# A change to a kernel

A Trainium2 kernel in Tile for eight cores. Each change is traced through the code before it is run; then its result is given, and at the end why.

## The inputs

From the reference program:

~~~python
kernel_name = 'mk_xattn_ffn_d1_seqx_r8_f92dd9'
~~~

The reference program's inputs, by name, type and shape, before any split over the cores:

~~~text
x: bfloat16 [64, 64, 128]
ctx_1024: bfloat16 [64, 64, 128]
L0_xattn_Wq: bfloat16 [128, 128]
L0_xattn_bq: bfloat16 [128]
L0_xattn_Wk: bfloat16 [128, 128]
L0_xattn_bk: bfloat16 [128]
L0_xattn_Wv: bfloat16 [128, 128]
L0_xattn_bv: bfloat16 [128]
L0_xattn_Wo: bfloat16 [128, 128]
L0_xattn_bo: bfloat16 [128]
L0_ffn_gate_w: bfloat16 [8, 128]
L0_ffn_W1: bfloat16 [8, 128, 128]
L0_ffn_b1: bfloat16 [8, 128]
L0_ffn_W2: bfloat16 [8, 128, 128]
L0_ffn_b2: bfloat16 [8, 128]
~~~

## The kernel

This version passes the check below.

~~~python
import numpy as np
from concourse import bass, mybir
from concourse.libnrt import (
    PhysicalAddress,
    get_dma_mask_from_physical,
    logical_to_physical_core_id,
)
CH = ("core_a", "core_b", "hbm")
BF = mybir.dt.bfloat16
F32 = mybir.dt.float32
I32 = mybir.dt.int32
ALU = mybir.AluOpType
ACT = mybir.ActivationFunctionType
AX = mybir.AxisListType
ENG = mybir.EngineType
CAP = 640.0
EPS = 1e-5
SC = float(1.0 / np.sqrt(np.float32(8.0)))
QMAX = 10.0
KMAX = 17.0
def input_shard_spec():
    return {"x": (CH, None, None), "ctx_1024": (CH, None, None)}
def _consts():
    p = np.arange(128)
    cols = [
        ((p % 32) // 8)[:, None] == np.arange(4)[None, :],
        (p // 8)[:, None] == np.arange(16)[None, :],
        ((p // 8)[:, None] == np.arange(16)[None, :]) * (KMAX / QMAX) ** 2,
        ((p % 32) // 2)[:, None] == np.arange(2)[None, :],
        np.eye(128) - 1.0 / 128,
        (p % 32 % 2)[:, None] == (p // 64)[None, :],
    ]
    return np.ascontiguousarray(np.concatenate([np.asarray(c, np.float32) for c in cols], axis=1))
def kernel(tc, ins, outs):
    nc = tc.nc
    table = _consts()
    ctab = nc.inline_tensor(table.astype(mybir.dt.np(BF)), name="ctab")
    with (
        tc.sbuf_pool(name="sb", bufs=1) as sb,
        tc.psum_pool(name="ps", bufs=1) as ps,
    ):
        with tc.manual_schedule(engines={ENG.PE, ENG.Activation, ENG.DVE, ENG.SP}):
            body(tc, sb, ps, ins, outs[0], ctab, table.shape[1])
def body(tc, sb, ps, ins, out, ctab, ncols):
    nc = tc.nc
    T = lambda shape, dt, name: sb.tile(shape, dt, name=name)
    S2 = lambda name: ps.tile([128, 2, 512], F32, name=name, tag="s", bufs=2)
    M = lambda shape, dt, name: ps.tile(shape, dt, name=name, tag="m", bufs=3)
    P = lambda shape, dt, name: ps.tile(shape, dt, name=name, tag="p", bufs=1)
    xt = T([128, 2, 2, 128], BF, "xt")
    ct = T([128, 2, 2, 128], BF, "ct")
    cst = T([128, ncols], BF, "cst")
    wn = T([128, 4, 128], BF, "wn")
    rows = T([128, 3, 128], BF, "rows")
    brow = T([128, 136], BF, "brow")
    gn = T([8, 128], BF, "gn")
    w1 = T([128, 8, 128], BF, "w1")
    w2 = T([128, 8, 128], BF, "w2")
    b1r = T([8, 128], BF, "b1r")
    b2r = T([8, 128], BF, "b2r")
    ones = T([128, 256], BF, "ones")
    ident = T([128, 128], BF, "ident")
    vmp = T([128, 8, 16, 9], BF, "vmp")
    thr = T([1, 9], F32, "thr")
    mhalf = T([128, 4], F32, "mhalf")
    exw = T([128, 2], F32, "exw")
    idg = T([128, 136], BF, "idg")
    nc.vector.memset(mhalf[:], -0.5)
    nc.vector.memset(ones[:], 1.0)
    nc.vector.memset(rows[:], 0.0)
    nc.gpsimd.memset(brow[:], 0.0)
    nc.vector.memset(vmp[:], 0.0)
    for b in range(2):
        nc.vector.memset(vmp[64 * b : 64 * b + 64, :, b::2, 8:9], 1.0)
    nc.gpsimd.memset(ident[:], 0.0)
    nc.gpsimd.affine_select(
        out=ident[:], in_=ident[:], compare_op=ALU.not_equal, fill=1.0, base=0, pattern=[[-1, 128]], channel_multiplier=1
    )
    nc.gpsimd.dma_start(out=rows[0:1, 2, :], in_=ins["L0_xattn_bv"][:].unsqueeze(0))
    nc.gpsimd.dma_start(out=brow[0:1, 0:128], in_=ins["L0_xattn_bo"][:].unsqueeze(0))
    nc.gpsimd.memset(thr[:, 0:8], CAP + 0.5)
    nc.gpsimd.memset(thr[:, 8:9], 1023.5)
    tok = lambda a: a.rearrange("b s d -> (b s) d").rearrange("(u p i) d -> p u i d", p=128, i=2)
    row = lambda n: ins["L0_xattn_" + n][:].unsqueeze(0)
    nc.sync.dma_start(out=xt[:], in_=tok(ins["x"]))
    nc.scalar.dma_start(out=ct[:], in_=tok(ins["ctx_1024"]))
    nc.scalar.activation(out=exw[:, 0:1], in_=mhalf[:, 0:1], func=ACT.Exp)
    nc.sync.dma_start(out=wn[:, 1, :], in_=ins["L0_xattn_Wk"][:, :])
    nc.scalar.dma_start(out=wn[:, 0, :], in_=ins["L0_xattn_Wq"][:, :])
    nc.sync.dma_start(out=rows[0:1, 0, :], in_=row("bk"))
    nc.scalar.dma_start(out=wn[:, 2, :], in_=ins["L0_xattn_Wv"][:, :])
    nc.sync.dma_start(out=cst[:], in_=ctab[:, :])
    nc.sync.dma_start(out=rows[0:1, 1, :], in_=row("bq"))
    nc.sync.dma_start(out=wn[:, 3, :], in_=ins["L0_xattn_Wo"][:, :])
    nc.sync.dma_start(out=gn[:], in_=ins["L0_ffn_gate_w"][:, :])
    nc.sync.dma_start(out=w1[:], in_=ins["L0_ffn_W1"].rearrange("e h f -> h e f"))
    nc.sync.dma_start(out=w2[:], in_=ins["L0_ffn_W2"].rearrange("e f h -> f e h"))
    nc.sync.dma_start(out=b1r[:], in_=ins["L0_ffn_b1"][:, :])
    nc.sync.dma_start(out=b2r[:], in_=ins["L0_ffn_b2"][:, :])
    maskh = cst[:, 0:4]
    hm = [cst[:, 4:20], cst[:, 20:36]]
    maskj = cst[:, 36:38]
    cen = cst[:, 38:166]
    selh = cst[:, 166:294]
    def bmaj(t, u):
        return t[:].rearrange("d (u c i p) -> d u i c p", u=2, c=4, i=2)[:, u]
    half = lambda a: a.rearrange("d i (c p) -> d i c p", c=4)
    st = T([128, 4, 6], F32, "st")
    mv = T([128, 4, 2], F32, "mv")
    ve = T([128, 4], F32, "ve")
    rstd = T([128, 4], F32, "rstd")
    ctT = T([128, 512], BF, "ctT")
    wT = T([128, 2, 128], BF, "wT")
    wvo = T([128, 264], BF, "wvo")
    wvT, wox = wvo[:, 0:128], wvo[:, 128:264]
    kT = T([128, 512], BF, "kT")
    qT = T([128, 512], BF, "qT")
    kx = T([128, 8, 4, 64], BF, "kx")
    xn = T([128, 4, 128], BF, "xn")
    xnT = T([128, 512], BF, "xnT")
    lo, hi = slice(0, 256), slice(256, 512)
    xT = T([128, 4, 128], BF, "xT")
    bcol = T([128, 1], F32, "bcol")
    boc = T([128, 1], BF, "boc")
    gT = T([128, 8], BF, "gT")
    def stats(u):
        ts = (2 * u, 2 * u + 1)
        for t in ts:
            nc.vector.bn_stats(out=st[:, t, :], in_=xt[:, u, t % 2, :])
        for t in ts:
            nc.vector.bn_aggr(out=mv[:, t, :], in_=st[:, t, :])
        c = slice(2 * u, 2 * u + 2)
        nc.vector.tensor_scalar(out=ve[:, c], in0=mv[:, c, 1], scalar1=EPS, scalar2=None, op0=ALU.add)
        nc.gpsimd.tensor_tensor(out=rstd[:, c], in0=ve[:, c], in1=mhalf[:, c], op=ALU.pow)
    def norm(t):
        nc.vector.tensor_scalar(
            out=xn[:, t, :], in0=xt[:, t // 2, t % 2, :],
            scalar1=mv[:, t, 0:1], scalar2=rstd[:, t : t + 1], op0=ALU.subtract, op1=ALU.mult,
        )
    def maskk(u):
        for h in range(4):
            nc.vector.tensor_scalar(
                out=kx[:, 4 * u : 4 * u + 4, h, :],
                in0=kT[:, 256 * u : 256 * u + 256].rearrange("p (c k) -> p c k", c=4),
                scalar1=maskh[:, h : h + 1], scalar2=None, op0=ALU.mult,
            )
    def wtrans(k, dst):
        nc.tensor.transpose(dst, wn[:, k, :], ident[:])
    def bias(dst, k):
        nc.tensor.matmul(dst, lhsT=rows[:, k, :], rhs=ones[:], start=True, stop=False)
    def proj(dst, k, rhs):
        nc.tensor.matmul(dst, lhsT=wT[:, k, :], rhs=rhs, start=False, stop=True)
    stats(0)
    stats(1)
    bank = lambda t, n: t.bitcast(BF)[:, 0 : 128 * n].rearrange("p (t d) -> p t d", d=128)
    pw = P([128, 256], F32, "pw")
    for _ in range(6):
        nc.tensor.matmul(pw[:], lhsT=ones[:, 0:128], rhs=ones[:], start=True, stop=True)
    px = P([128, 4, 128], BF, "px")
    for t in range(4):
        nc.tensor.transpose(px[:, t, :], xt[:, t // 2, t % 2, :], ident[:])
    pc = bank(S2("s_c")[:, 0, :], 4)
    for t in range(4):
        nc.tensor.transpose(pc[:, t, :], ct[:, t // 2, t % 2, :], ident[:])
    s_w = S2("s_w")
    pwk, pwq, pwv = (bank(s_w[:, k, 128 * j : 128 * j + 128], n) for k, j, n in ((0, 0, 1), (0, 2, 1), (1, 0, 2)))
    nc.tensor.transpose(pwk[:, 0, :], wn[:, 1, :], ident[:])
    nc.scalar.copy(out=bmaj(ctT, 0), in_=half(pc[:, 0:2, :]))
    nc.scalar.copy(out=wT[:, 1, :], in_=pwk[:, 0, :])
    nc.scalar.copy(out=bmaj(ctT, 1), in_=half(pc[:, 2:4, :]))
    nc.scalar.copy(out=xT[:, 0:2, :], in_=px[:, 0:2, :])
    pk = [M([128, 256], F32, f"pk{u}") for u in range(2)]
    bias(pk[0][:], 0)
    bias(pk[1][:], 0)
    norm(0)
    norm(1)
    proj(pk[0][:], 1, ctT[:, lo])
    nc.scalar.copy(out=kT[:, lo], in_=pk[0][:])
    nc.tensor.transpose(pwq[:, 0, :], wn[:, 0, :], ident[:])
    nc.vector.tensor_copy(out=wT[:, 0, :], in_=pwq[:, 0, :])
    pn = [M([128, 2, 128], BF, "pn0")]
    for t in (0, 1):
        nc.tensor.transpose(pn[0][:, t, :], xn[:, t, :], ident[:])
    proj(pk[1][:], 1, ctT[:, hi])
    nc.scalar.copy(out=bmaj(xnT, 0), in_=half(pn[0][:]))
    nc.scalar.copy(out=kT[:, hi], in_=pk[1][:])
    norm(2)
    norm(3)
    maskk(0)
    pq = [M([128, 256], F32, "pq0")]
    bias(pq[0][:], 1)
    for k in range(2):
        nc.tensor.transpose(pwv[:, k, :], wn[:, 2 + k, :], ident[:])
    nc.scalar.copy(out=wvo[:, 0:256], in_=pwv.rearrange("p t d -> p (t d)"))
    proj(pq[0][:], 0, xnT[:, lo])
    nc.scalar.copy(out=qT[:, lo], in_=pq[0][:])
    pn.append(M([128, 2, 128], BF, "pn1"))
    for t in (2, 3):
        nc.tensor.transpose(pn[1][:, t - 2, :], xn[:, t, :], ident[:])
    nc.scalar.copy(out=bmaj(xnT, 1), in_=half(pn[1][:]))
    nc.scalar.copy(out=xT[:, 2:4, :], in_=px[:, 2:4, :])
    maskk(1)
    pt = [T([128, 4, 512], BF, f"pt{u}") for u in range(2)]
    def scoresT(u, tiles):
        for v in range(2):
            for b in range(2):
                for j in range(2):
                    for g, (s, k) in tiles.items():
                        r = slice(32 * g, 32 * g + 32)
                        n = 4 * u + 2 * v + b
                        o = 256 * v + 128 * b + 64 * j
                        nc.tensor.matmul(
                            s[:, k, o : o + 64],
                            lhsT=kx[r, n, 2 * j : 2 * j + 2, :].rearrange("p h k -> p (h k)"),
                            rhs=qT[r, 64 * n : 64 * n + 64], start=True, stop=True,
                        )
    def expo(dst, src):
        nc.scalar.activation(out=dst, in_=src, func=ACT.Exp, scale=SC)
    def expn(u, v, gp, s):
        c = slice(256 * v, 256 * v + 256)
        expo(pt[u][:, 2 * gp : 2 * gp + 2, c], s[:, :, c])
    def values(po, src, vm, gs):
        for g in gs:
            for j in range(2):
                for b in range(2):
                    o = 128 * b + 64 * j
                    h = 4 * g + 2 * j
                    nc.tensor.matmul(
                        po[64 * b : 64 * b + 64, h : h + 2, :].rearrange("p h d -> p (h d)"),
                        lhsT=src(g)[:, o : o + 64],
                        rhs=vm[:, b, h : h + 2, :].rearrange("p h d -> p (h d)"), start=True, stop=True,
                    )
    def scale(po, rec, on, h0, h1):
        h = slice(h0, h1)
        nc.vector.reciprocal(out=rec[:, h, :], in_=po[:, h, 8:9])
        nc.vector.tensor_tensor(
            out=on[:, h, :], in0=po[:, h, 0:8], in1=rec[:, h, :].to_broadcast([128, h1 - h0, 8]), op=ALU.mult
        )
    def transposed(on, pot):
        nc.tensor.transpose(pot, on[:].rearrange("p h d -> p (h d)"), ident[:])
    imaj = lambda a: a.rearrange("d (i b p) -> d b i p", i=2, b=2)
    bmj = lambda a: a.rearrange("d (b i p) -> d b i p", b=2, i=2)
    x1b = [T([128, 256], BF, f"x1b{u}") for u in range(2)]
    lg = T([128, 4, 8], F32, "lg")
    mx = T([128, 4, 8], F32, "mx")
    sel = T([128, 4, 8], BF, "sel")
    def residual(u, p1, r=slice(0, 128)):
        for i in range(2):
            nc.tensor.matmul(p1[r, i, :], lhsT=xT[:, 2 * u + i, r], rhs=idg[:], start=(i == 0), stop=False)
        nc.tensor.matmul(
            p1[r], lhsT=ones[:, r], rhs=brow[:].unsqueeze(1).to_broadcast([128, 2, 136]), start=False, stop=False
        )
    def project(n, p1, oT):
        r = slice(64 * (n % 2), 64 * (n % 2) + 64)
        for i in range(2):
            nc.tensor.matmul(p1[r, i, :], lhsT=oT[:, 64 * i : 64 * i + 64], rhs=wox, start=False, stop=(i == 1))
    def logits(n, p1):
        u, r = n // 2, slice(64 * (n % 2), 64 * (n % 2) + 64)
        nc.vector.tensor_copy(out=lg[r, 2 * u : 2 * u + 2, :], in_=p1[r, :, 128:136])
    def route(u):
        for i in range(2):
            nc.vector.max(out=mx[:, 2 * u + i, :], in_=lg[:, 2 * u + i, :])
        nc.vector.tensor_tensor(
            out=sel[:, 2 * u : 2 * u + 2, :], in0=lg[:, 2 * u : 2 * u + 2, :],
            in1=mx[:, 2 * u : 2 * u + 2, 1:2].to_broadcast([128, 2, 8]), op=ALU.is_ge,
        )
    cnt = T([1, 9], F32, "cnt")
    sq = [T([128, 512], BF, f"sq{k}") for k in range(2)]
    nmax = T([128, 1], F32, "nmax")
    okh = T([128, 1], BF, "okh")
    nc.gpsimd.tensor_tensor(out=sq[0][:], in0=kT[:], in1=kT[:], op=ALU.mult)
    def bound():
        pn2 = P([128, 2, 4, 16], F32, "pn2")
        for k in range(2):
            for t in range(4):
                nc.tensor.matmul(
                    pn2[:, k, t, :], lhsT=sq[k][:, 128 * t : 128 * t + 128], rhs=hm[k], start=True, stop=True
                )
        nc.vector.tensor_reduce(out=nmax[:], in_=pn2[:], axis=AX.XYZ, op=ALU.max)
        nc.vector.tensor_scalar(out=okh[:], in0=nmax[:], scalar1=KMAX * KMAX, scalar2=None, op0=ALU.is_le)
    rec = [T([128, 16, 1], F32, f"rec{n}") for n in range(4)]
    on = [T([128, 16, 8], BF, f"on{n}") for n in range(4)]
    oT = [T([128, 128], BF, f"oT{n}") for n in range(4)]
    pair = lambda n: vmp[:, 2 * n : 2 * n + 2]
    probs = lambda n: lambda g: pt[n // 2][:, g, 256 * (n % 2) : 256 * (n % 2) + 256]
    s0 = [S2("s00"), S2("s01")]
    scoresT(0, {g: (s0[g // 2], g % 2) for g in range(4)})
    pq.append(M([128, 256], F32, "pq1"))
    bias(pq[1][:], 1)
    proj(pq[1][:], 0, xnT[:, hi])
    nc.vector.tensor_copy(out=qT[:, hi], in_=pq[1][:])
    nc.gpsimd.tensor_copy(out=idg[:, 0:128], in_=ident[:])
    nc.gpsimd.tensor_tensor(out=sq[1][:], in0=qT[:], in1=qT[:], op=ALU.mult)
    pb = P([128, 2, 8], F32, "pb")
    nc.tensor.matmul(pb[:, 0, 0:1], lhsT=rows[:, 2, :], rhs=ones[:, 0:1], start=True, stop=True)
    nc.tensor.matmul(pb[:, 0, 1:2], lhsT=brow[:, 0:128], rhs=ones[:, 0:1], start=True, stop=True)
    nc.tensor.matmul(pb[:, 1, :], lhsT=gn[:], rhs=ident[0:8, 0:8], start=True, stop=True)
    nc.vector.tensor_copy(out=bcol[:], in_=pb[:, 0, 0:1])
    nc.vector.tensor_copy(out=boc[:], in_=pb[:, 0, 1:2])
    nc.vector.tensor_copy(out=gT[:], in_=pb[:, 1, :])
    pv = M([128, 8, 8, 8], F32, "pv")
    for p in range(2):
        for n in range(8):
            nc.tensor.matmul(
                pv[64 * p : 64 * p + 64, n], lhsT=ctT[:, 64 * n : 64 * n + 64],
                rhs=wvT.rearrange("e (j p d) -> e p j d", p=2, d=8)[:, p], start=True, stop=True,
            )
    def evac_v(p, copy):
        r = slice(64 * p, 64 * p + 64)
        copy(out=vmp[r, :, p::2, 0:8], in_=pv[r])
    pg2 = P([128, 8], F32, "pg2")
    nc.tensor.matmul(pg2[:], lhsT=cen, rhs=gT[:], start=True, stop=True)
    nc.vector.tensor_copy(out=idg[:, 128:136], in_=pg2[:])
    evac_v(0, nc.vector.tensor_copy)
    pg3 = P([128, 16], F32, "pg3")
    nc.tensor.matmul(pg3[:, 0:8], lhsT=wn[:, 3, :], rhs=idg[:, 128:136], start=True, stop=True)
    nc.tensor.matmul(pg3[0:1, 8:16], lhsT=boc[:], rhs=idg[:, 128:136], start=True, stop=True)
    evac_v(1, nc.vector.tensor_copy)
    nc.vector.tensor_copy(out=wox[:, 128:136], in_=pg3[:, 0:8])
    nc.vector.tensor_copy(out=brow[0:1, 128:136], in_=pg3[0:1, 8:16])
    acc, po = {}, {}
    def pairs(n):
        acc[n] = M([128, 512], F32, f"acc{n}")
        po[n] = acc[n][:, 0:144].rearrange("p (h d) -> p h d", d=9)
    pp = {}
    def biased(act, out, in_):
        if act:
            nc.scalar.activation(out=out, in_=in_, func=ACT.Identity, bias=bcol[:, 0:1])
        else:
            nc.vector.tensor_scalar(out=out, in0=in_, scalar1=bcol[:, 0:1], scalar2=None, op0=ALU.add)
    pots = {}
    def head(n):
        pot = pots[n % 2]
        transposed(on[n], pot)
        biased(n < 3, imaj(oT[n][:]), bmj(pot))
    def tail(n):
        u, r = n // 2, slice(64 * (n % 2), 64 * (n % 2) + 64)
        p1 = pp[n]
        project(n, p1, oT[n])
        xo = x1b[u][r, :].rearrange("p (i d) -> p i d", i=2)
        if n == 3:
            nc.scalar.copy(out=xo[:, 0, :], in_=p1[r, 0, 0:128])
            nc.vector.tensor_copy(out=xo[:, 1, :], in_=p1[r, 1, 0:128])
        else:
            nc.scalar.copy(out=xo, in_=p1[r, :, 0:128])
    expn(0, 0, 0, s0[0])
    expn(0, 0, 1, s0[1])
    expn(0, 1, 0, s0[0])
    expn(0, 1, 1, s0[1])
    s1 = [S2("s10"), S2("s11")]
    for gp in range(2):
        scoresT(1, {2 * gp + k: (s1[gp], k) for k in range(2)})
    for v in range(2):
        for gp in range(2):
            expn(1, v, gp, s1[gp])
    def av(n, gs):
        if 0 in gs:
            pairs(n)
        values(po[n], probs(n), pair(n), gs)
    def norm_o(n):
        scale(po[n], rec[n], on[n], 0, 16)
    av(0, range(4))
    norm_o(0)
    av(1, range(4))
    norm_o(1)
    pp[0] = pp[1] = P([128, 2, 136], F32, "p10")
    residual(0, pp[0])
    av(2, range(4))
    norm_o(2)
    pots[0] = S2("potA")[:, 0, 0:64].bitcast(BF)
    head(0)
    av(3, range(4))
    norm_o(3)
    pots[1] = M([128, 128], BF, "potB")[:]
    head(1)
    tail(0)
    head(2)
    pp[2] = S2("p12")[:, 0, 0:272].rearrange("p (i d) -> p i d", i=2)
    residual(1, pp[2], slice(0, 64))
    head(3)
    tail(1)
    pp[3] = M([128, 2, 136], F32, "p13")
    residual(1, pp[3], slice(64, 128))
    tail(2)
    logits(0, pp[0])
    logits(1, pp[1])
    tail(3)
    bound()
    logits(2, pp[2])
    logits(3, pp[3])
    route(0)
    route(1)
    every = [T([128, 8, 256], BF, f"every{u}") for u in range(2)]
    allc = T([1, 8, 9], F32, "allc")
    def counts(n=""):
        pcn = P([1, 9], F32, "pcn" + n)
        nc.tensor.matmul(pcn[:, 8:9], lhsT=okh[:], rhs=ones[:, 0:1], start=True, stop=True)
        for t in range(4):
            nc.tensor.matmul(pcn[:, 0:8], lhsT=ones[:, 0:1], rhs=sel[:, t, :], start=(t == 0), stop=(t == 3))
        nc.vector.tensor_copy(out=cnt[:], in_=pcn[:])
    counts()
    ov = out.rearrange("b s d -> (b s) d").rearrange("(r u p i) d -> u p r (i d)", r=8, u=2, i=2)
    with tc.collective(
        replica_groups=[list(range(8))], shared_outs=[every[0][:], every[1][:], allc[:]], sems=5
    ) as cc:
        for arm in tc.SwitchCoreId([ENG.Pool, ENG.SP], n=512):
            r = arm.logical % 8
            phys = lambda k: logical_to_physical_core_id(arm.logical - r + k, arm.node_id_4)
            tgt = PhysicalAddress.from_phys(phys(0), node_id=arm.node_id_4)
            mask = get_dma_mask_from_physical(int(arm) % 128, phys(0))
            sl = lambda n: slice(64 * (n % 2), 64 * (n % 2) + 64)
            if r != 0:
                for n in range(4):
                    cc.remote_dma(
                        every[n // 2][sl(n), r, :], x1b[n // 2][sl(n), :], remote_sem=cc.sems[n],
                        pid=tgt.pnc, routing_id=tgt.rid, dma_engine_mask=mask,
                    )
            if r == 0:
                tot = sum(bin(get_dma_mask_from_physical(phys(k), phys(0))).count("1") for k in range(1, 8))
                for n in range(4):
                    if n % 3 == 0:
                        nc.sync.dma_start(out=ov[n // 3, :, 0], in_=x1b[n // 3][:])
                    cc.wait_inc(cc.sems[n], tot, acquire=[every[n // 2][sl(n)]])
                    nc.sync.dma_start(out=ov[n // 2, sl(n), 1:8], in_=every[n // 2][sl(n), 1:8])
        inc = cc.remote_dma_broadcast_einops(allc[:], cnt[:], remote_sem=cc.sems[4], repeat="R p e -> S p R e")
        cc.wait_inc(cc.sems[4], inc, acquire=[allc[:]])
    tot9 = T([1, 9], F32, "tot9")
    code = T([1, 1], I32, "code")
    def total(src):
        nc.vector.tensor_reduce(out=tot9[:], in_=src.rearrange("p r e -> p e r"), axis=AX.X, op=ALU.add)
    total(allc[:])
    flag = T([1, 9], I32, "flag")
    nc.vector.tensor_tensor(out=flag[:], in0=tot9[:], in1=thr[:], op=ALU.is_lt)
    with nc.allow_low_precision(reason="small integers"):
        nc.vector.tensor_reduce(out=code[:], in_=flag[:], axis=AX.X, op=ALU.add)
    need = nc.values_load(
        code[:], min_val=0, max_val=9, skip_runtime_bounds_check_because="a sum of nine flags"
    )
    def guarded():
        qc = T([128, 128], BF, "g_q")
        kc = T([128, 2, 4, 64], BF, "g_k")
        vc = T([128, 2, 16, 9], BF, "g_v")
        mexp = T([128, 4, 32], BF, "g_mexp")
        mx2 = T([128, 2, 128], BF, "g_mx2")
        ptc = T([128, 4, 256], BF, "g_pt")
        grec = T([128, 16, 1], F32, "g_rec")
        gon = T([128, 16, 8], BF, "g_on")
        goT = T([128, 4, 128], BF, "g_oT")
        nc.vector.memset(mexp[:], 0.0)
        with tc.For_i(0, 4, 1) as n:
            nc.vector.tensor_copy(out=qc[:], in_=qT[:, bass.ds(n * 128, 128)])
            nc.vector.tensor_copy(out=kc[:], in_=kx[:, bass.ds(n * 2, 2)])
            nc.vector.tensor_copy(out=vc[:], in_=vmp[:, bass.ds(n * 2, 2)])
            for g in range(4):
                r = slice(32 * g, 32 * g + 32)
                s = M([128, 4, 64], F32, f"g_s{g}")
                for b in range(2):
                    nc.tensor.matmul(
                        s[64 * b : 64 * b + 64], lhsT=qc[r, 64 * b : 64 * b + 64], rhs=kc[r, b], start=True, stop=True
                    )
                nc.vector.tensor_reduce(out=mexp[:, g, 0:4], in_=s[:], axis=AX.X, op=ALU.max, negate=True)
            pm = M([128, 128], BF, "g_pm")
            nc.tensor.transpose(pm[:], mexp[:].rearrange("p g h -> p (g h)"), ident[:])
            for j in range(2):
                nc.vector.tensor_scalar(out=mx2[:, j, :], in0=pm[:], scalar1=maskj[:, j : j + 1], scalar2=None, op0=ALU.mult)
            po = P([128, 16, 9], F32, "g_po")
            for g in range(4):
                r = slice(32 * g, 32 * g + 32)
                s = M([128, 256], F32, f"g_st{g}")
                nc.tensor.matmul(
                    s[:], lhsT=selh[r, :], rhs=mx2[r].rearrange("p j (b q) -> p b j q", b=2), start=True, stop=False
                )
                for b in range(2):
                    for j in range(2):
                        o = 128 * b + 64 * j
                        nc.tensor.matmul(
                            s[:, o : o + 64], lhsT=kc[r, b, 2 * j : 2 * j + 2, :].rearrange("p h k -> p (h k)"),
                            rhs=qc[r, 64 * b : 64 * b + 64], start=False, stop=(b == 1 and j == 1),
                        )
                expo(ptc[:, g, :], s[:])
            values(po, lambda g: ptc[:, g, :], vc[:], range(4))
            scale(po, grec, gon, 0, 16)
            pt_ = M([128, 128], BF, "g_pot")
            transposed(gon, pt_[:])
            biased(False, goT[:, bass.ds(n, 1), :].rearrange("d n (i b p) -> d (n b) i p", i=2, b=2), bmj(pt_[:]))
        for u in range(2):
            p = P([128, 2, 136], F32, f"g_p1{u}")
            residual(u, p[:])
            for n in (2 * u, 2 * u + 1):
                project(n, p, goT[:, n, :])
            nc.vector.tensor_copy(out=x1b[u][:].rearrange("p (i d) -> p i d", i=2), in_=p[:, :, 0:128])
            for n in (2 * u, 2 * u + 1):
                logits(n, p)
        route(0)
        route(1)
        counts("g")
        again = T([1, 8, 9], F32, "g_allc")
        with tc.collective(replica_groups=[list(range(8))], shared_outs=[again[:]], sems=1) as cc:
            inc = cc.remote_dma_broadcast_einops(again[:], cnt[:], remote_sem=cc.sems[0], repeat="R p e -> S p R e")
            cc.wait_inc(cc.sems[0], inc, acquire=[again[:]])
        total(again[:])
    with tc.If(need > 0):
        unsafe = nc.values_load(
            flag[:, 8:9], min_val=0, max_val=1, skip_runtime_bounds_check_because="a flag"
        )
        with tc.If(unsafe > 0):
            guarded()
        ffn(tc, T, M, P, S2, x1b, lg, mx, sel, tot9[:, 0:8], ident, ones, w1, w2, b1r, b2r, out)
def ffn(tc, T, M, P, S2, x1b, lg, mx, sel, tot8, ident, ones, w1, w2, b1r, b2r, out):
    nc = tc.nc
    tile = lambda t: x1b[t // 2][:, 128 * (t % 2) : 128 * (t % 2) + 128]
    st = T([128, 4, 6], F32, "f_st")
    mv = T([128, 4, 2], F32, "f_mv")
    for t in range(4):
        nc.vector.bn_stats(out=st[:, t, :], in_=tile(t))
    for t in range(4):
        nc.vector.bn_aggr(out=mv[:, t, :], in_=st[:, t, :])
    ve = T([128, 4], F32, "f_ve")
    nc.vector.tensor_scalar(out=ve[:], in0=mv[:, :, 1], scalar1=EPS, scalar2=None, op0=ALU.add)
    rstd = T([128, 4], F32, "f_rstd")
    nc.scalar.activation(out=ve[:], in_=ve[:], func=ACT.Ln)
    nc.scalar.activation(out=rstd[:], in_=ve[:], func=ACT.Exp, scale=-0.5)
    xn = T([128, 4, 128], BF, "f_xn")
    for t in range(4):
        nc.vector.tensor_scalar(
            out=xn[:, t, :], in0=tile(t), scalar1=mv[:, t, 0:1], scalar2=rstd[:, t : t + 1],
            op0=ALU.subtract, op1=ALU.mult,
        )
    pn = M([128, 4, 128], BF, "f_pn")
    for t in range(4):
        nc.tensor.transpose(pn[:, t, :], xn[:, t, :], ident[:])
    xnT = T([128, 4, 128], BF, "f_xnT")
    nc.scalar.copy(out=xnT[:], in_=pn[:])
    pb = M([128, 8], BF, "f_pb")
    nc.tensor.transpose(pb[:], b1r[:], ident[0:8, 0:8])
    b1c = T([128, 8], F32, "f_b1c")
    nc.vector.tensor_copy(out=b1c[:], in_=pb[:])
    sh = T([128, 4, 8], F32, "f_sh")
    nc.vector.tensor_tensor(out=sh[:], in0=lg[:], in1=mx[:, :, 0:1].to_broadcast([128, 4, 8]), op=ALU.subtract)
    nc.vector.tensor_tensor(out=sh[:], in0=sh[:], in1=rstd[:].unsqueeze(2).to_broadcast([128, 4, 8]), op=ALU.mult)
    ex = T([128, 4, 8], F32, "f_ex")
    nc.scalar.activation(out=ex[:], in_=sh[:], func=ACT.Exp)
    sm = T([128, 4, 1], F32, "f_sm")
    nc.vector.tensor_reduce(out=sm[:], in_=ex[:], axis=AX.X, op=ALU.add)
    nc.vector.reciprocal(out=sm[:], in_=sm[:])
    nc.vector.tensor_tensor(out=ex[:], in0=ex[:], in1=sm[:].to_broadcast([128, 4, 8]), op=ALU.mult)
    nc.vector.tensor_tensor(out=ex[:], in0=ex[:], in1=sel[:], op=ALU.mult)
    keep = T([1, 8], BF, "f_keep")
    nc.vector.tensor_scalar(out=keep[:], in0=tot8, scalar1=CAP, scalar2=None, op0=ALU.is_le)
    pkp = M([128, 8], F32, "f_pkp")
    nc.tensor.matmul(pkp[:], lhsT=ones[0:1, 0:128], rhs=keep[:], start=True, stop=True)
    keepb = T([128, 1, 8], F32, "f_keepb")
    nc.vector.tensor_copy(out=keepb[:, 0, :], in_=pkp[:])
    comb = T([128, 4, 8], BF, "f_comb")
    nc.vector.tensor_tensor(out=comb[:], in0=ex[:], in1=keepb[:].to_broadcast([128, 4, 8]), op=ALU.mult)
    pct = M([8, 4, 128], BF, "f_pct")
    for t in range(4):
        nc.tensor.transpose(pct[:, t, :], comb[:, t, :], ident[:])
    cT = T([8, 4, 128], BF, "f_cT")
    nc.vector.tensor_copy(out=cT[:], in_=pct[:])
    pick = T([8, 8, 128], BF, "f_pick")
    nc.vector.tensor_copy(out=pick[:], in_=ident[0:8, 0:8].unsqueeze(2).to_broadcast([8, 8, 128]))
    hs = T([128, 8, 512], BF, "f_hs")
    for e in range(8):
        z = S2(f"f_z{e}")[:, 0, :]
        nc.tensor.matmul(z, lhsT=w1[:, e, :], rhs=xnT[:].rearrange("d t p -> d (t p)"), start=True, stop=True)
        h = T([128, 512], BF, f"f_h{e}")
        nc.scalar.activation(out=h[:], in_=z, func=ACT.Relu, bias=b1c[:, e : e + 1])
        cb = S2(f"f_cb{e}")[:, 0, :]
        nc.tensor.matmul(cb, lhsT=pick[:, e, :], rhs=cT[:].rearrange("e t p -> e (t p)"), start=True, stop=True)
        nc.vector.tensor_tensor(out=hs[:, e, :], in0=cb, in1=h[:], op=ALU.mult)
    py = S2("f_py")[:, 0, :]
    nc.tensor.matmul(py, lhsT=b2r[:], rhs=cT[:].rearrange("e t p -> e (t p)"), start=True, stop=False)
    for e in range(8):
        nc.tensor.matmul(py, lhsT=w2[:, e, :], rhs=hs[:, e, :], start=False, stop=(e == 7))
    yT = T([128, 512], BF, "f_yT")
    nc.scalar.copy(out=yT[:], in_=py)
    pyt = M([128, 4, 128], BF, "f_pyt")
    for t in range(4):
        nc.tensor.transpose(pyt[:, t, :], yT[:, 128 * t : 128 * t + 128], ident[:])
    res = T([128, 512], BF, "f_res")
    for u in range(2):
        nc.vector.tensor_tensor(
            out=res[:, 256 * u : 256 * u + 256], in0=pyt[:, 2 * u : 2 * u + 2, :].rearrange("p t d -> p (t d)"),
            in1=x1b[u][:], op=ALU.add,
        )
    full = T([128, 8, 512], BF, "f_full")
    with tc.collective(replica_groups=[list(range(8))], shared_outs=[full[:]], sems=1) as cc:
        inc = cc.remote_dma_broadcast_einops(full[:], res[:], remote_sem=cc.sems[0], repeat="R p f -> S p R f")
        cc.wait_inc(cc.sems[0], inc, acquire=[full[:]])
    for u in range(2):
        nc.sync.dma_start(
            out=out.rearrange("b s d -> (b s) d").rearrange("(r u p i) d -> u p r (i d)", r=8, u=2, i=2)[u],
            in_=full[:, :, 256 * u : 256 * u + 256],
        )
~~~

## The check

Each version is built for the chip and then run in the instruction-level simulator with its race detector on. The run must end, and the outputs must be finite and agree with the reference within bounds. A version can fail by a data race, a semaphore race, a deadlock, NaN or inf, wrong values, a read of memory that it has not written, or a refusal by the build. The simulator fills memory that was never written with NaN and refuses most reads of bytes that still belong to an earlier tile. Tile gives a tile its slot at its first write; tiles of one tag take their slots in the order in which the code first writes them, while other ready work may be reordered; a deadlock over slots is found when the kernel is built.

## Change 1, to the kernel above

~~~diff
--- before.py
+++ after.py
@@ -60,7 +60,7 @@
     b2r = T([8, 128], BF, "b2r")
     ones = T([128, 256], BF, "ones")
     ident = T([128, 128], BF, "ident")
-    vmp = T([128, 8, 16, 9], BF, "vmp")
+    vmp = T([128, 8, 8, 9], BF, "vmp")
     thr = T([1, 9], F32, "thr")
     mhalf = T([128, 4], F32, "mhalf")
     exw = T([128, 2], F32, "exw")
@@ -69,9 +69,7 @@
     nc.vector.memset(ones[:], 1.0)
     nc.vector.memset(rows[:], 0.0)
     nc.gpsimd.memset(brow[:], 0.0)
-    nc.vector.memset(vmp[:], 0.0)
-    for b in range(2):
-        nc.vector.memset(vmp[64 * b : 64 * b + 64, :, b::2, 8:9], 1.0)
+    nc.vector.memset(vmp[:, :, :, 8:9], 1.0)
     nc.gpsimd.memset(ident[:], 0.0)
     nc.gpsimd.affine_select(
         out=ident[:], in_=ident[:], compare_op=ALU.not_equal, fill=1.0, base=0, pattern=[[-1, 128]], channel_multiplier=1
@@ -102,8 +100,8 @@
     maskj = cst[:, 36:38]
     cen = cst[:, 38:166]
     selh = cst[:, 166:294]
-    def bmaj(t, u):
-        return t[:].rearrange("d (u c i p) -> d u i c p", u=2, c=4, i=2)[:, u]
+    def bmaj(t, u, cs=slice(0, 4)):
+        return t[:].rearrange("d (u c i p) -> d u i c p", u=2, c=4, i=2)[:, u, :, cs]
     half = lambda a: a.rearrange("d i (c p) -> d i c p", c=4)
     st = T([128, 4, 6], F32, "st")
     mv = T([128, 4, 2], F32, "mv")
@@ -131,26 +129,25 @@
             nc.vector.bn_aggr(out=mv[:, t, :], in_=st[:, t, :])
         c = slice(2 * u, 2 * u + 2)
         nc.vector.tensor_scalar(out=ve[:, c], in0=mv[:, c, 1], scalar1=EPS, scalar2=None, op0=ALU.add)
+    def stats_pow(u):
+        c = slice(2 * u, 2 * u + 2)
         nc.gpsimd.tensor_tensor(out=rstd[:, c], in0=ve[:, c], in1=mhalf[:, c], op=ALU.pow)
-    def norm(t):
-        nc.vector.tensor_scalar(
+    def norm(t, eng):
+        eng.tensor_scalar(
             out=xn[:, t, :], in0=xt[:, t // 2, t % 2, :],
             scalar1=mv[:, t, 0:1], scalar2=rstd[:, t : t + 1], op0=ALU.subtract, op1=ALU.mult,
         )
-    def maskk(u):
-        for h in range(4):
-            nc.vector.tensor_scalar(
-                out=kx[:, 4 * u : 4 * u + 4, h, :],
-                in0=kT[:, 256 * u : 256 * u + 256].rearrange("p (c k) -> p c k", c=4),
-                scalar1=maskh[:, h : h + 1], scalar2=None, op0=ALU.mult,
-            )
-    def wtrans(k, dst):
-        nc.tensor.transpose(dst, wn[:, k, :], ident[:])
+    def maskk(eng, h, b0, b1):
+        eng.tensor_scalar(
+            out=kx[:, b0:b1, h, :], in0=kT[:, 64 * b0 : 64 * b1].rearrange("p (c k) -> p c k", k=64),
+            scalar1=maskh[:, h : h + 1], scalar2=None, op0=ALU.mult,
+        )
     def bias(dst, k):
         nc.tensor.matmul(dst, lhsT=rows[:, k, :], rhs=ones[:], start=True, stop=False)
     def proj(dst, k, rhs):
         nc.tensor.matmul(dst, lhsT=wT[:, k, :], rhs=rhs, start=False, stop=True)
     stats(0)
+    stats_pow(0)
     stats(1)
     bank = lambda t, n: t.bitcast(BF)[:, 0 : 128 * n].rearrange("p (t d) -> p t d", d=128)
     pw = P([128, 256], F32, "pw")
@@ -172,8 +169,10 @@
     pk = [M([128, 256], F32, f"pk{u}") for u in range(2)]
     bias(pk[0][:], 0)
     bias(pk[1][:], 0)
-    norm(0)
-    norm(1)
+    norm(0, nc.vector)
+    norm(1, nc.gpsimd)
+    stats_pow(1)
+    nc.vector.tensor_copy(out=xT[:, 2:4, :], in_=px[:, 2:4, :])
     proj(pk[0][:], 1, ctT[:, lo])
     nc.scalar.copy(out=kT[:, lo], in_=pk[0][:])
     nc.tensor.transpose(pwq[:, 0, :], wn[:, 0, :], ident[:])
@@ -181,28 +180,35 @@
     pn = [M([128, 2, 128], BF, "pn0")]
     for t in (0, 1):
         nc.tensor.transpose(pn[0][:, t, :], xn[:, t, :], ident[:])
+    c0, c1 = slice(0, 2), slice(2, 4)
+    nc.scalar.copy(out=bmaj(xnT, 0, c0), in_=half(pn[0][:])[:, :, c0])
+    nc.vector.tensor_copy(out=bmaj(xnT, 0, c1), in_=half(pn[0][:])[:, :, c1])
     proj(pk[1][:], 1, ctT[:, hi])
-    nc.scalar.copy(out=bmaj(xnT, 0), in_=half(pn[0][:]))
     nc.scalar.copy(out=kT[:, hi], in_=pk[1][:])
-    norm(2)
-    norm(3)
-    maskk(0)
-    pq = [M([128, 256], F32, "pq0")]
-    bias(pq[0][:], 1)
+    norm(2, nc.gpsimd)
+    norm(3, nc.gpsimd)
+    for b in (0, 2):
+        for h in range(4):
+            maskk(nc.vector, h, b, b + 2)
+    pq = [M([128, 128], F32, "pq00"), P([128, 128], F32, "pq01")]
+    for v in range(2):
+        nc.tensor.matmul(pq[v][:], lhsT=rows[:, 1, :], rhs=ones[:, 0:128], start=True, stop=False)
     for k in range(2):
         nc.tensor.transpose(pwv[:, k, :], wn[:, 2 + k, :], ident[:])
-    nc.scalar.copy(out=wvo[:, 0:256], in_=pwv.rearrange("p t d -> p (t d)"))
-    proj(pq[0][:], 0, xnT[:, lo])
-    nc.scalar.copy(out=qT[:, lo], in_=pq[0][:])
+    for v in range(2):
+        c = slice(128 * v, 128 * v + 128)
+        nc.tensor.matmul(pq[v][:], lhsT=wT[:, 0, :], rhs=xnT[:, c], start=False, stop=True)
+        nc.scalar.copy(out=qT[:, c], in_=pq[v][:])
+    nc.vector.tensor_copy(out=wvo[:, 0:256], in_=pwv.rearrange("p t d -> p (t d)"))
     pn.append(M([128, 2, 128], BF, "pn1"))
     for t in (2, 3):
         nc.tensor.transpose(pn[1][:, t - 2, :], xn[:, t, :], ident[:])
     nc.scalar.copy(out=bmaj(xnT, 1), in_=half(pn[1][:]))
-    nc.scalar.copy(out=xT[:, 2:4, :], in_=px[:, 2:4, :])
-    maskk(1)
+    for h in range(4):
+        maskk(nc.vector if h < 2 else nc.gpsimd, h, 4, 8)
     pt = [T([128, 4, 512], BF, f"pt{u}") for u in range(2)]
-    def scoresT(u, tiles):
-        for v in range(2):
+    def scoresT(u, tiles, vs=(0, 1)):
+        for v in vs:
             for b in range(2):
                 for j in range(2):
                     for g, (s, k) in tiles.items():
@@ -222,19 +228,19 @@
     def values(po, src, vm, gs):
         for g in gs:
             for j in range(2):
-                for b in range(2):
-                    o = 128 * b + 64 * j
-                    h = 4 * g + 2 * j
-                    nc.tensor.matmul(
-                        po[64 * b : 64 * b + 64, h : h + 2, :].rearrange("p h d -> p (h d)"),
-                        lhsT=src(g)[:, o : o + 64],
-                        rhs=vm[:, b, h : h + 2, :].rearrange("p h d -> p (h d)"), start=True, stop=True,
-                    )
+                for p in range(2):
+                    r = slice(64 * p, 64 * p + 64)
+                    for b in range(2):
+                        o = 128 * b + 64 * j
+                        nc.tensor.matmul(
+                            po[64 * b : 64 * b + 64, 4 * g + 2 * j + p - 4 * gs[0], :], lhsT=src(g)[r, o : o + 64],
+                            rhs=vm[r, b, 2 * g + j, :], start=True, stop=True,
+                        )
     def scale(po, rec, on, h0, h1):
         h = slice(h0, h1)
-        nc.vector.reciprocal(out=rec[:, h, :], in_=po[:, h, 8:9])
+        nc.vector.reciprocal(out=rec[:, h, :], in_=po[:, :, 8:9])
         nc.vector.tensor_tensor(
-            out=on[:, h, :], in0=po[:, h, 0:8], in1=rec[:, h, :].to_broadcast([128, h1 - h0, 8]), op=ALU.mult
+            out=on[:, h, :], in0=po[:, :, 0:8], in1=rec[:, h, :].to_broadcast([128, h1 - h0, 8]), op=ALU.mult
         )
     def transposed(on, pot):
         nc.tensor.transpose(pot, on[:].rearrange("p h d -> p (h d)"), ident[:])
@@ -284,13 +290,11 @@
     pair = lambda n: vmp[:, 2 * n : 2 * n + 2]
     probs = lambda n: lambda g: pt[n // 2][:, g, 256 * (n % 2) : 256 * (n % 2) + 256]
     s0 = [S2("s00"), S2("s01")]
-    scoresT(0, {g: (s0[g // 2], g % 2) for g in range(4)})
+    for v in range(2):
+        scoresT(0, {g: (s0[g // 2], g % 2) for g in range(4)}, (v,))
     pq.append(M([128, 256], F32, "pq1"))
-    bias(pq[1][:], 1)
-    proj(pq[1][:], 0, xnT[:, hi])
-    nc.vector.tensor_copy(out=qT[:, hi], in_=pq[1][:])
-    nc.gpsimd.tensor_copy(out=idg[:, 0:128], in_=ident[:])
-    nc.gpsimd.tensor_tensor(out=sq[1][:], in0=qT[:], in1=qT[:], op=ALU.mult)
+    bias(pq[2][:], 1)
+    proj(pq[2][:], 0, xnT[:, hi])
     pb = P([128, 2, 8], F32, "pb")
     nc.tensor.matmul(pb[:, 0, 0:1], lhsT=rows[:, 2, :], rhs=ones[:, 0:1], start=True, stop=True)
     nc.tensor.matmul(pb[:, 0, 1:2], lhsT=brow[:, 0:128], rhs=ones[:, 0:1], start=True, stop=True)
@@ -305,34 +309,40 @@
                 pv[64 * p : 64 * p + 64, n], lhsT=ctT[:, 64 * n : 64 * n + 64],
                 rhs=wvT.rearrange("e (j p d) -> e p j d", p=2, d=8)[:, p], start=True, stop=True,
             )
-    def evac_v(p, copy):
-        r = slice(64 * p, 64 * p + 64)
-        copy(out=vmp[r, :, p::2, 0:8], in_=pv[r])
     pg2 = P([128, 8], F32, "pg2")
     nc.tensor.matmul(pg2[:], lhsT=cen, rhs=gT[:], start=True, stop=True)
+    nc.vector.tensor_copy(out=qT[:, hi], in_=pq[2][:])
     nc.vector.tensor_copy(out=idg[:, 128:136], in_=pg2[:])
-    evac_v(0, nc.vector.tensor_copy)
+    nc.gpsimd.tensor_copy(out=idg[:, 0:128], in_=ident[:])
+    nc.gpsimd.tensor_tensor(out=sq[0][:], in0=kT[:], in1=kT[:], op=ALU.mult)
+    nc.gpsimd.tensor_tensor(out=sq[1][:], in0=qT[:], in1=qT[:], op=ALU.mult)
+    for u in range(2):
+        nc.vector.tensor_copy(out=vmp[:, 4 * u : 4 * u + 4, :, 0:8], in_=pv[:, 4 * u : 4 * u + 4])
+    for gp in range(2):
+        for v in range(2):
+            expn(0, v, gp, s0[gp])
+    s1 = [S2("s10")]
+    scoresT(1, {k: (s1[0], k) for k in range(2)})
     pg3 = P([128, 16], F32, "pg3")
     nc.tensor.matmul(pg3[:, 0:8], lhsT=wn[:, 3, :], rhs=idg[:, 128:136], start=True, stop=True)
     nc.tensor.matmul(pg3[0:1, 8:16], lhsT=boc[:], rhs=idg[:, 128:136], start=True, stop=True)
-    evac_v(1, nc.vector.tensor_copy)
     nc.vector.tensor_copy(out=wox[:, 128:136], in_=pg3[:, 0:8])
     nc.vector.tensor_copy(out=brow[0:1, 128:136], in_=pg3[0:1, 8:16])
-    acc, po = {}, {}
-    def pairs(n):
-        acc[n] = M([128, 512], F32, f"acc{n}")
-        po[n] = acc[n][:, 0:144].rearrange("p (h d) -> p h d", d=9)
-    pp = {}
-    def biased(act, out, in_):
-        if act:
+    acc = {}
+    def av(n, gs, tile):
+        acc[n, gs[0]] = tile[:, 0 : 36 * len(gs)].rearrange("p (h d) -> p h d", d=9)
+        values(acc[n, gs[0]], probs(n), pair(n), gs)
+    def norm_o(n, gs):
+        scale(acc[n, gs[0]], rec[n], on[n], 4 * gs[0], 4 * gs[-1] + 4)
+    pp, pots = {}, {}
+    def biased(eng, out, in_):
+        if eng is nc.scalar:
             nc.scalar.activation(out=out, in_=in_, func=ACT.Identity, bias=bcol[:, 0:1])
         else:
-            nc.vector.tensor_scalar(out=out, in0=in_, scalar1=bcol[:, 0:1], scalar2=None, op0=ALU.add)
-    pots = {}
-    def head(n):
-        pot = pots[n % 2]
-        transposed(on[n], pot)
-        biased(n < 3, imaj(oT[n][:]), bmj(pot))
+            eng.tensor_scalar(out=out, in0=in_, scalar1=bcol[:, 0:1], scalar2=None, op0=ALU.add)
+    def head(n, eng):
+        transposed(on[n], pots[n])
+        biased(eng, imaj(oT[n][:]), bmj(pots[n]))
     def tail(n):
         u, r = n // 2, slice(64 * (n % 2), 64 * (n % 2) + 64)
         p1 = pp[n]
@@ -343,45 +353,42 @@
             nc.vector.tensor_copy(out=xo[:, 1, :], in_=p1[r, 1, 0:128])
         else:
             nc.scalar.copy(out=xo, in_=p1[r, :, 0:128])
-    expn(0, 0, 0, s0[0])
-    expn(0, 0, 1, s0[1])
-    expn(0, 1, 0, s0[0])
-    expn(0, 1, 1, s0[1])
-    s1 = [S2("s10"), S2("s11")]
+    MB = lambda name: M([128, 512], F32, name)[:]
+    SB = lambda name: S2(name)[:, 0, :]
+    pbank = lambda t: t[:, 0:272].rearrange("p (i d) -> p i d", i=2)
+    every_g, g01, g23 = range(4), range(2), range(2, 4)
+    av(0, every_g, MB("acc0"))
+    norm_o(0, every_g)
+    s1.append(S2("s11"))
+    scoresT(1, {2 + k: (s1[1], k) for k in range(2)})
     for gp in range(2):
-        scoresT(1, {2 * gp + k: (s1[gp], k) for k in range(2)})
-    for v in range(2):
-        for gp in range(2):
+        for v in range(2):
             expn(1, v, gp, s1[gp])
-    def av(n, gs):
-        if 0 in gs:
-            pairs(n)
-        values(po[n], probs(n), pair(n), gs)
-    def norm_o(n):
-        scale(po[n], rec[n], on[n], 0, 16)
-    av(0, range(4))
-    norm_o(0)
-    av(1, range(4))
-    norm_o(1)
+    av(1, every_g, MB("acc1"))
+    norm_o(1, every_g)
+    pots[0] = MB("potA")[:, 0:64].bitcast(BF)
+    head(0, nc.vector)
     pp[0] = pp[1] = P([128, 2, 136], F32, "p10")
     residual(0, pp[0])
-    av(2, range(4))
-    norm_o(2)
-    pots[0] = S2("potA")[:, 0, 0:64].bitcast(BF)
-    head(0)
-    av(3, range(4))
-    norm_o(3)
-    pots[1] = M([128, 128], BF, "potB")[:]
-    head(1)
+    av(2, every_g, MB("acc2"))
+    norm_o(2, every_g)
+    av(3, g01, SB("acc3a"))
+    norm_o(3, g01)
     tail(0)
-    head(2)
-    pp[2] = S2("p12")[:, 0, 0:272].rearrange("p (i d) -> p i d", i=2)
+    av(3, g23, SB("acc3b"))
+    norm_o(3, g23)
+    pots[1] = MB("potB")[:, 0:64].bitcast(BF)
+    head(1, nc.scalar)
+    pots[2] = MB("potC")[:, 0:64].bitcast(BF)
+    head(2, nc.scalar)
+    tail(1)
+    pots[3] = MB("potD")[:, 0:64].bitcast(BF)
+    pp[2] = pbank(SB("p12"))
     residual(1, pp[2], slice(0, 64))
-    head(3)
-    tail(1)
-    pp[3] = M([128, 2, 136], F32, "p13")
+    head(3, nc.vector)
+    tail(2)
+    pp[3] = pbank(SB("p13"))
     residual(1, pp[3], slice(64, 128))
-    tail(2)
     logits(0, pp[0])
     logits(1, pp[1])
     tail(3)
@@ -417,9 +424,9 @@
                     )
             if r == 0:
                 tot = sum(bin(get_dma_mask_from_physical(phys(k), phys(0))).count("1") for k in range(1, 8))
+                for u in range(2):
+                    nc.sync.dma_start(out=ov[u, :, 0], in_=x1b[u][:])
                 for n in range(4):
-                    if n % 3 == 0:
-                        nc.sync.dma_start(out=ov[n // 3, :, 0], in_=x1b[n // 3][:])
                     cc.wait_inc(cc.sems[n], tot, acquire=[every[n // 2][sl(n)]])
                     nc.sync.dma_start(out=ov[n // 2, sl(n), 1:8], in_=every[n // 2][sl(n), 1:8])
         inc = cc.remote_dma_broadcast_einops(allc[:], cnt[:], remote_sem=cc.sems[4], repeat="R p e -> S p R e")
@@ -439,7 +446,7 @@
     def guarded():
         qc = T([128, 128], BF, "g_q")
         kc = T([128, 2, 4, 64], BF, "g_k")
-        vc = T([128, 2, 16, 9], BF, "g_v")
+        vc = T([128, 2, 8, 9], BF, "g_v")
         mexp = T([128, 4, 32], BF, "g_mexp")
         mx2 = T([128, 2, 128], BF, "g_mx2")
         ptc = T([128, 4, 256], BF, "g_pt")
@@ -479,10 +486,10 @@
                         )
                 expo(ptc[:, g, :], s[:])
             values(po, lambda g: ptc[:, g, :], vc[:], range(4))
-            scale(po, grec, gon, 0, 16)
+            scale(po[:], grec, gon, 0, 16)
             pt_ = M([128, 128], BF, "g_pot")
             transposed(gon, pt_[:])
-            biased(False, goT[:, bass.ds(n, 1), :].rearrange("d n (i b p) -> d (n b) i p", i=2, b=2), bmj(pt_[:]))
+            biased(nc.vector, goT[:, bass.ds(n, 1), :].rearrange("d n (i b p) -> d (n b) i p", i=2, b=2), bmj(pt_[:]))
         for u in range(2):
             p = P([128, 2, 136], F32, f"g_p1{u}")
             residual(u, p[:])
~~~

### Trace

1. Hunks in order.
   - `vmp` shrinks to `[128, 8, 8, 9]`; the zero fill goes and a ones column is written everywhere.
   - `bmaj` gains `cs`.
   - `stats` splits off `stats_pow`; `norm` and `maskk` take an engine.
   - The `px` tail copy moves to VectorE and earlier.
   - The evacuation of `pn0` is split between ScalarE and VectorE.
   - `pq0` becomes `pq00` (tag m) and `pq01` (tag p).
   - The `wvo` copy moves to VectorE; part of `maskk` moves to GpSimd.
   - `values` gets a loop over `p` with 64-row operands; `scale` takes a whole view.
   - The `sq`, `qT` and `idg` copies move, and `pv` is evacuated in two full-height copies.
   - Scores, `acc`, `pots` and `p12`/`p13` are reordered over tags m and s.
   - The SP stores of `x1b` both go before the waits.
   - `guarded` follows the new shapes.

2. `vmp` bytes: are all of them written before they are read? Columns 0:8 come from `vmp[:, 4 * u : 4 * u + 4, :, 0:8]`, in=`pv[:, 4u:4u+4]`, for u = 0 and 1. Column 8 comes from the memset over all partitions. Nothing is left unwritten without the zero fill. `pv` is `[128, 8, 8, 8]`, which matches per half `[128, 4, 8, 8]`.

3. Head indices. Scores put head parity p on partitions 64p (`"p h k -> p (h k)"` with h = 2j:2j+2). `pv` puts parity p on partitions 64p, from the `(j p d)` split. `vm[r, b, 2 * g + j, :]` on rows 64p is therefore head 2(2g+j)+p = 4g+2j+p, and the output index is `4 * g + 2 * j + p - 4 * gs[0]`. First: g=0, j=0, p=0 gives 0. Last of `g23`: 12+2+1-8 = 7 in an 8-head view of 72 columns. The values agree, and `scale` writes `on[:, 8:16]` from that view.

4. Tag p, one slot: px, pq01, pb, pg2, pg3, p10, pn2, pcn. Can `pq01` wait for ever on `px`? Its readers are the ScalarE copy of `px[:, 0:2]` and the VectorE copy of `px[:, 2:4]`, placed after `norm(0)`; neither depends on `pq01`. `pb` waits for the ScalarE `qT` copy. `pg2` needs `gT`, copied earlier on VectorE. `pg3` needs the `idg[:, 128:136]` copy, which follows the `qT` hi copy, whose matmul is already issued. `p10` waits for the `wox` and `brow` copies. No cycle.

5. Tag m, three slots: pk0, pk1, pn0, pq00, pn1, pq1, pv, acc0, acc1, potA, acc2, potB, potC, potD. The fourth needs the kT lo copy, pn1 the kT hi copy, pq1 both halves of the `pn0` copy, pv the first `qT` copy, acc0 the `xnT` hi copy, acc1 the VectorE `qT` hi copy, potA the `pv` copies, acc2 `norm_o(0)`, potB `norm_o(1)`, potC `head(0)`, potD `norm_o(2)`. Each release stands earlier in the text than the write that waits for it, so none waits on later TensorE work.

6. Tag s, two slots: s_c, s_w, s00, s01, s10, s11, acc3a, acc3b, p12, p13. s01 needs the `wvo` copy on VectorE, which precedes the last `maskk`. s10 needs `expn(0, v, 0)` for v = 0 and 1, written before `scoresT(1, ...)`. acc3a needs both `expn(1, v, 0)`; p12 needs `norm_o(3, g01)`; p13 needs `norm_o(3, g23)`. All come earlier, so a slot deadlock is closed.

7. Moved operands. GpSimd `norm(1..3)` and `maskk` use `xt`, `mv`, `rstd`, `kT` and `maskh`, all in SBUF, so the ban on PSUM for GpSimd is not touched. `half(pn[0][:])[:, :, c0]` and `bmaj(xnT, 0, c0)` both have shape d, i=2, c=2, p=32. `sq[0]` is written before `bound()`. The two readers of `pn0` are on different engines in one bank, and Tile serializes two engines within a tile.

8. Row tiles. Old `values` used `lhsT=src(g)[:, o : o + 64]`, all 128 rows, so one full-height row tile served every write. The new code has `lhsT=src(g)[r, o : o + 64]` with `r = slice(64 * p, 64 * p + 64)`. First trips for n=0, g=0, j=0:
   - p=0, b=0: rows 0-63, output partitions 0-63, columns 0-8 of `acc0`.
   - p=0, b=1: rows 0-63, output partitions 64-127.
   - p=1, b=0: rows 64-127, output partitions 0-63, columns 9-17 of the same bank.
   - p=1, b=1: rows 64-127, output partitions 64-127.
   Then j=1 returns to rows 0-63. A middle trip (g=2, j=0) alternates the same way in columns 72-89, and the last (g=3, j=1) in columns 126-143.

9. Does anything order the row-0 and row-64 writes? Both are on TensorE and touch disjoint columns, so no data dependency exists. The Trainium skill's tensor-engine page says matmuls in distinct row groups run concurrently, starting about 4 ns apart, so queue order does not keep the writes apart. Its PSUM page says different row tiles may not access one PSUM bank at the same time, that software must synchronize them, and that such writes into one bank × quadrant raise `PSUM_COLLISION` at four or more fp32 columns. Here there are 9 columns in quadrants 0-1, then 2-3. Tile gives two TensorE instructions only queue order, which is not enough across row tiles. All 16 heads of `acc0` lie in one 2 KiB bank, so no bank separation closes the question.

10. Does the other tiled code share this? `scoresT` sends row tile g to `(s0[g // 2], g % 2)`, one bank per g, and the new `{k: (s1[0], k)}` and `{2 + k: (s1[1], k)}` keep that. `guarded` takes a separate `M` tile per g for its scores. Only `values` breaks the pattern, in acc0, acc1, acc2, acc3a and acc3b, and in `g_po`.

11. Remaining places. `scale(po[:], grec, gon, 0, 16)` sees 16 heads, matching `g_po`. `vc` `[128, 2, 8, 9]` matches the `vmp` slice. The early `ov[u, :, 0]` stores read `x1b`, whose writers Tile tracks. `head(0, nc.vector)` reads `bcol`, copied long before.

12. Weighing: slots, shapes, initialization and head mapping all close. The one fault is step 8's: two row tiles write one PSUM bank and quadrant with nothing between them, on the main path, first in `av(0, every_g, MB("acc0"))`. The forecast is a PSUM bank conflict reported as a race, with the remaining doubt being whether the simulator's detector covers pairs of TensorE writes.

Verdict before the run: it fails with a data race (chance of passing: 27 in 100).

### Result

The version failed with a data race.

~~~text
concourse.bass_interp.WorkerRaceCondition: Worker process crashed during simulation: 1 (exit code 1), 2 (exit code 1), 3 (exit code 1), 4 (exit code 1), 5 (exit code 1), 6 (exit code 1), 7 (exit code 1), 8 (exit code 1)
Worker 1 raised bass_rust.PsumBankConflict: PSUM bank conflict (core 0): PE WRITE(acc0_367) and the earlier PE WRITE(acc0_367) both use PSUM bank 6, partitions 0-31, and nothing orders them: the earlier instruction is PE instruction #206 and engine PE is only synchronized with PE instructions through #168. PSUM collision: two Tensor Engine matmuls from different row tiles (stationary operands at SBUF partitions 0 and 64, tiling mode 64x64) write the same PSUM bank quadrant (partitions 0-63 and 0-63) without ordering. The PE array runs different row tiles of one tiling mode concurrently; on trn [cut]
Prior Instruction I-368 :  PE Matmult wait:S[DVE_88]>=35 out=[dt.float32@acc0_367_set:[[512, 64], [1, 9]]] in=[dt.bfloat16@vmp_115_set:[[576, 64], [1, 9]], dt.bfloat16@pt0_246_set:[[2048, 64], [1, 64]]] start_tensor_calc=True stop_tensor_calc=True tile_size=(64, 64) tile_position=(0, 0) ldweights=False  layer=timed_kernel
Current Instruction I-370 :  PE Matmult out=[dt.float32@acc0_367_set+9:[[512, 64], [1, 9]]] in=[dt.bfloat16@vmp_115_set+36864:[[576, 64], [1, 9]], dt.bfloat16@pt0_246_set+131072:[[2048, 64], [1, 64]]] start_tensor_calc=True stop_tensor_calc=True tile_size=(64, 64) tile_position=(64, 0) ldweights=False  layer=timed_kernel
Prior Instruction Traceback:
File "kernel.py", line 43, in kernel
body(tc, sb, ps, ins, outs[0], ctab, table.shape[1])
File "kernel.py", line 360, in body
av(0, every_g, MB("acc0"))
File "kernel.py", line 334, in av
values(acc[n, gs[0]], probs(n), pair(n), gs)
~~~

## Trying a fix

Steps 8 and 9 found it. PE WRITE(acc0_367) I-368 and I-370 are `values` with `p` 0 and 1, stationary partitions 0 and 64, columns `+0` and `+9`, bank 6. Each parity needs its own bank, in `g_po` too.

~~~diff
--- before.py
+++ after.py
@@ -234,13 +234,15 @@
                         o = 128 * b + 64 * j
                         nc.tensor.matmul(
-                            po[64 * b : 64 * b + 64, 4 * g + 2 * j + p - 4 * gs[0], :], lhsT=src(g)[r, o : o + 64],
+                            po[p][64 * b : 64 * b + 64, 2 * g + j - 2 * gs[0], :], lhsT=src(g)[r, o : o + 64],
                             rhs=vm[r, b, 2 * g + j, :], start=True, stop=True,
                         )
     def scale(po, rec, on, h0, h1):
-        h = slice(h0, h1)
-        nc.vector.reciprocal(out=rec[:, h, :], in_=po[:, :, 8:9])
-        nc.vector.tensor_tensor(
-            out=on[:, h, :], in0=po[:, :, 0:8], in1=rec[:, h, :].to_broadcast([128, h1 - h0, 8]), op=ALU.mult
-        )
+        for p in range(2):
+            h = slice(h0 + p, h1, 2)
+            nc.vector.reciprocal(out=rec[:, h, :], in_=po[p][:, :, 8:9])
+            nc.vector.tensor_tensor(
+                out=on[:, h, :], in0=po[p][:, :, 0:8],
+                in1=rec[:, h, :].to_broadcast([128, (h1 - h0) // 2, 8]), op=ALU.mult,
+            )
     def transposed(on, pot):
         nc.tensor.transpose(pot, on[:].rearrange("p h d -> p (h d)"), ident[:])
@@ -330,6 +332,6 @@
     nc.vector.tensor_copy(out=brow[0:1, 128:136], in_=pg3[0:1, 8:16])
     acc = {}
-    def av(n, gs, tile):
-        acc[n, gs[0]] = tile[:, 0 : 36 * len(gs)].rearrange("p (h d) -> p h d", d=9)
+    def av(n, gs, banks):
+        acc[n, gs[0]] = [t[:, 0 : 18 * len(gs)].rearrange("p (h d) -> p h d", d=9) for t in banks]
         values(acc[n, gs[0]], probs(n), pair(n), gs)
     def norm_o(n, gs):
@@ -356,7 +358,11 @@
     MB = lambda name: M([128, 512], F32, name)[:]
     SB = lambda name: S2(name)[:, 0, :]
+    MM = lambda name: [MB(name + c) for c in ("_e", "_o")]
+    def SS(name):
+        t = S2(name)
+        return [t[:, k, :] for k in range(2)]
     pbank = lambda t: t[:, 0:272].rearrange("p (i d) -> p i d", i=2)
     every_g, g01, g23 = range(4), range(2), range(2, 4)
-    av(0, every_g, MB("acc0"))
+    av(0, every_g, MM("acc0"))
     norm_o(0, every_g)
     s1.append(S2("s11"))
@@ -365,5 +371,5 @@
         for v in range(2):
             expn(1, v, gp, s1[gp])
-    av(1, every_g, MB("acc1"))
+    av(1, every_g, MM("acc1"))
     norm_o(1, every_g)
     pots[0] = MB("potA")[:, 0:64].bitcast(BF)
@@ -371,10 +377,10 @@
     pp[0] = pp[1] = P([128, 2, 136], F32, "p10")
     residual(0, pp[0])
-    av(2, every_g, MB("acc2"))
+    av(2, every_g, MM("acc2"))
     norm_o(2, every_g)
-    av(3, g01, SB("acc3a"))
+    av(3, g01, SS("acc3a"))
     norm_o(3, g01)
     tail(0)
-    av(3, g23, SB("acc3b"))
+    av(3, g23, SS("acc3b"))
     norm_o(3, g23)
     pots[1] = MB("potB")[:, 0:64].bitcast(BF)
@@ -471,5 +477,6 @@
             for j in range(2):
                 nc.vector.tensor_scalar(out=mx2[:, j, :], in0=pm[:], scalar1=maskj[:, j : j + 1], scalar2=None, op0=ALU.mult)
-            po = P([128, 16, 9], F32, "g_po")
+            gpo = S2("g_po")
+            po = [gpo[:, k, 0:72].rearrange("p (h d) -> p h d", d=9) for k in range(2)]
             for g in range(4):
                 r = slice(32 * g, 32 * g + 32)
@@ -487,5 +494,5 @@
                 expo(ptc[:, g, :], s[:])
             values(po, lambda g: ptc[:, g, :], vc[:], range(4))
-            scale(po[:], grec, gon, 0, 16)
+            scale(po, grec, gon, 0, 16)
             pt_ = M([128, 128], BF, "g_pot")
             transposed(gon, pt_[:])
~~~

Each bank now receives writes from one row tile, and reuse in tags m and s passes through a reader. PSUM stays at 4 + 3 + 1 banks. The second acc1 tile and `potA` wait for `norm_o(0)`, and both acc2 tiles for `norm_o(1)` at the latest, all earlier in the text, so no slot cycle appears. Head `4 * gs[0]` + 2h + p comes from bank p, entry h. The remaining risk is a later fault in the reordered tail or the guarded path that this stop hid. Chance of passing: 83 in 100.

The patched version passed the check.

The run confirms that separate banks end the reported conflict; it was not run on a chip. The patch cures the fault and keeps the half-height operands. It adds waits: acc2, for one, now waits for `norm_o(1)`, where `norm_o(0)` sufficed. "Each parity needs its own bank" is too strong, since ordering would also serve. The `g_po` hunk was not tested alone.

## Why change 1 failed

The deciding rule is the PSUM page's: different row tiles of one tiling mode may not write one bank quadrant at once, and software must keep them apart, for instance by ordering or by banks. Before the change, full-height operands over the zero-padded 16-head `vmp` gave every write the same row tile, so queue order was enough. A chip would be harmed: the Trainium skill reports error 1004 for such writes at this width.

The trace in hindsight. Steps 8 and 9 decided it: they named the pair and why queue order does not separate it. Step 4 is incomplete: "Tag p, one slot: px, pq01" leaves out `pw`, the first tile of that tag; the main path has nine, not eight. `pw` has no reader, so the no-cycle finding stands. Step 1 is loose in saying that the `sq` copies move: only the `sq[1]` product moves, while the `sq[0]` product before `def bound()` stays and a second, identical one is added later, which does no harm. The message settles step 12's doubt: the detector does cover pairs of TensorE writes. The patched version keeps the GpSimd operands and the main path's orders of tags p and s (`g_po`, in `guarded`, moves from p to s), which supports steps 4, 6 and 7 in the simulator. On the main path its tag m holds three more tiles than step 5 lists, so that step's waits changed from acc0 on.

To carry over. When a change slices a matmul's stationary operand by partition, list the row tile, the tiling mode and the PSUM bank and quadrants of the matmuls: different row tiles of one tiling mode writing one bank quadrant need ordering, or separate banks or quadrants, or one row tile, even at disjoint columns on one queue.
